# Two mixture-of-experts feed-forward layers around a multi-head retention layer

A Trainium2 kernel in raw Bass, and a series of changes to it. Each change is traced through the code, then its result is given.

The kernel runs a feed-forward layer, a retention layer and a second feed-forward layer over 8,192 tokens, with one hand-written instruction stream per engine. Each feed-forward layer normalises rows into `xn`, scores them, scatters them to expert slots in DRAM by indirect DMA, and runs 56 jobs: 16 shared-expert tiles and 40 routed jobs, 20 for each half of the tokens. TensorE transposes and multiplies, ScalarE rounds weights and activations to the high part, VectorE makes the low part, chooses experts and combines results, Pool issues scatters and gathers, and SP issues most loads. Many buffers share bytes: weight staging, `w_up2`, `w_down1`, `big1` and the retention buffers all lie over bytes that other tensors use at other times. Producers, consumers and reuse of bytes are ordered by semaphore counts and each engine's program order.

## The inputs

The reference program's inputs, by name, type and shape:

~~~text
L0_attn_x: float32 [32, 256, 128]
L0_attn_W_qk: float32 [128, 256]
L0_attn_b_qk: float32 [256]
L0_attn_W_v: float32 [128, 256]
L0_attn_b_v: float32 [256]
L0_attn_W_g: float32 [128, 256]
L0_attn_b_g: float32 [256]
L0_attn_W_o: float32 [256, 128]
L0_attn_b_o: float32 [128]
L0_ffn_Wfc_s: float32 [128, 512]
L0_ffn_bfc_s: float32 [512]
L0_ffn_Wproj_s: float32 [512, 128]
L0_ffn_bproj_s: float32 [128]
L0_ffn_Wr: float32 [128, 8]
L0_ffn_Wfc: float32 [8, 128, 512]
L0_ffn_bfc: float32 [8, 512]
L0_ffn_Wproj: float32 [8, 512, 128]
L0_ffn_bproj: float32 [8, 128]
~~~

## The kernel

This version passes the check below. Parts that the changes do not touch are left out, as marked.

~~~python
import math
from contextlib import ExitStack
import numpy as np
import concourse.bass as bass
from concourse import mybir
F32 = mybir.dt.float32
F32R = mybir.dt.float32r
U32 = mybir.dt.uint32
I32 = mybir.dt.int32
ALU = mybir.AluOpType
ACT = mybir.ActivationFunctionType
AX = mybir.AxisListType
ds = bass.ds
P = 128
SEQ = 256
TB = SEQ // P
HEADS, KD, VD = 16, 8, 16
VB = HEADS * VD
HID = 512
NE = 8
EX = NE + 1
JOB = 512
SUB = JOB // P
CH = HID // P
TOKENS = 32 * SEQ
SEQS = TOKENS // SEQ
BLOCKS = TOKENS // P
HALF = BLOCKS // 2
TILES = TOKENS // JOB
GRAIN = JOB // 2
MOST = TOKENS // 2 // GRAIN
PAIR_JOBS = NE // 2
HALF_JOBS = -(-(TOKENS // GRAIN + NE - 1) // 2)
ENTRIES = HALF_JOBS + PAIR_JOBS
JOBS = 2 * HALF_JOBS
LN_EPS = 1e-5
RMS_EPS = float(np.finfo(np.float32).eps)
DENOM_LO, DENOM_HI = 1.0, 50000.0
UP_RING, G_RING = 3, 8
PAIRS = HEADS // 2
QUADS, A_RING = HEADS // 4, 2
ROUTE, PLACE = 12, 42
HALF_TILES = TILES // 2
UP_SETS, STAGES = 3, 3
TURN_AT, SPLIT_AT, COUNT_AT, PLACE_AT = 1, 4, 15, 17
ROUTING_STEPS = {12: 4, 13: 5, 14: 5, 16: 1, 18: 12, 19: 12, 20: 12}
SHARED_FIRST = (16, 13)
CAUSAL = 3 * P
ROW = 2 * HID
C_ID, C_BEFORE, C_IOTA = 0, P, 2 * P
C_LOWER = C_IOTA + NE
C_FULL = C_LOWER + NE * NE
C_EVEN = C_FULL + MOST
C_ENTRY = C_EVEN + PAIR_JOBS
C_END = C_ENTRY + 2 * ENTRIES
def job_order():
    shared = [("shared", t) for t in range(TILES)]
    pairs, whole = ([[("routed", HALF_JOBS * half + k) for k in ks] for half in range(2)]
                    for ks in (range(PAIR_JOBS), range(PAIR_JOBS, HALF_JOBS)))
    routed_order = []
    for half in range(2):
        for i, pair in enumerate(pairs[half]):
# ... lines 63 to 66 left out
    for layer in range(2):
        order = shared[:SHARED_FIRST[layer]] + routed_order + shared[SHARED_FIRST[layer]:]
        for at, (kind, k) in enumerate(order):
            routed = kind == "routed"
            pair = routed and k % HALF_JOBS < PAIR_JOBS
            sets = range(sets_before, sets_before + (2 if pair else 1 if routed else 0))
            entry = ENTRIES * (k // HALF_JOBS) + (2 * (k % HALF_JOBS) if pair else k % HALF_JOBS + PAIR_JOBS)
# ... lines 74 to 78 left out
            sets_before += len(sets)
    return jobs
def set_users(jobs):
    return {s: (job, i) for job in jobs for i, s in enumerate(job["sets"])}
def down_schedule(jobs):
    users, slots, last = set_users(jobs), {}, -1
    for s, (job, i) in sorted(users.items()):
# ... lines 86 to 89 left out
        last = at
    return slots
def ffn_programs(nc, m):
    sb, pb, sem = m["placed"]("ffn", m["region"]), m["bank"], m["sem"]
# ... lines 94 to 99 left out
    eps, half_neg, euler, egap = m["eps"], m["half_neg"], m["euler"], m["egap"]
    xn = sb("xn", [P, BLOCKS, P])
    again = m["placed"]("ffn_again", m["region"])
    w_up = [again("w_up2", [P, 2, HID], F32R)]
    w_down = [sb("w_down0", [P, 2, HID], F32R), again("w_down1", [P, 2, HID], F32R)]
    big_odd = again("big1", [P, 4 * JOB])
    w_up = [sb(f"w_up{i}", [P, 2, HID], F32R) for i in range(2)] + w_up
    big_even = m["placed"]("ffn_big", m["region"] + 4 * (BLOCKS * P + 6 * HID))("big0", [P, 4 * JOB])
    h = [sb(f"h{i}", [P, 2 * JOB]) for i in range(4)]
    const, ones = sb("const", [P, C_END]), sb("ones", [P, P])
# ... lines 110 to 116 left out
    logits = sb("logits", [P, HALF, NE])
    gap, egap1 = sb("gap", [P, BLOCKS]), sb("egap1", [P, BLOCKS])
    best = [sb(f"best{i}", [P, HALF]) for i in range(2)]
    number, total, counts = sb("number", [P, HALF]), sb("total", [P, NE]), sb("counts", [P, NE])
    parts_of, start, end = (sb(n, [P, 2, NE]) for n in ("parts_of", "start", "end"))
    first_slot, whole_slots, shift = (sb(n, [P, NE]) for n in ("first_slot", "whole_slots", "shift"))
    pairs, above = sb("pairs", [P, 2, NE, NE]), sb("above", [P, PAIR_JOBS])
    pad, over, slot_f = sb("pad", [P, 1]), sb("over", [P, ENTRIES]), sb("slot_f", [P, BLOCKS])
    expert, table = sb("expert", [P, ENTRIES]), sb("table", [P, 2 * ENTRIES], I32)
    x_hi, x_lo = sb("x_hi", [P, JOB], F32R), sb("x_lo", [P, JOB], F32R)
# ... lines 127 to 130 left out
    y_sb, y_rows = xf[0], sb("y_rows", [P, SUB, P])
    staging = m["placed"]("ffn_stage", m["region"] + 4 * BLOCKS * P)
    stage = [staging(f"stage{i}", [P, ROW])[:] for i in range(STAGES)]
    up_ps = [pb(i) for i in range(UP_RING)]
    y_ps, t_ps, b_ps = pb(3), pb(4), pb(5)
    turn_ps, r_ps = pb(6), pb(7)
    logits_ps, counts_ps, total_ps = r_ps[:, 0:HALF * NE], r_ps[0:BLOCKS, HALF * NE:HALF * NE + NE], r_ps[:, HALF * NE + NE:HALF * NE + 2 * NE]
    loaded_x = [sem(f"loaded_x{i}") for i in range(3)]
    loaded_small, loaded_const = sem("loaded_small"), sem("loaded_const")
    loaded_w = [sem(f"loaded_w{i}") for i in range(STAGES)]
    w_hi_done, w_lo_done = sem("w_hi_done"), sem("w_lo_done")
    cleared, stored, preset = [sem(f"cleared{i}") for i in range(2)], sem("stored"), sem("preset")
    var_eps1, rstd1_done, shift_done = sem("var_eps1"), sem("rstd1_done"), sem("shift_done")
    stats_step, var_eps, rstd_done, xn_done = sem("stats_step"), sem("var_eps"), sem("rstd_done"), sem("xn_done")
    xn_turned, xf_done, logits_done = sem("xn_turned"), sem("xf_done"), sem("logits_done")
    route, gap_done, egap_done, gate_step = sem("route"), sem("gap_done"), sem("egap_done"), sem("gate_step")
    counted, placed, totalled = sem("counted"), sem("placed"), sem("totalled")
    table_done, slots_done = sem("table_done"), sem("slots_done")
    x_loaded = [sem(f"x_loaded{i}") for i in range(2)]
    x_turned, x_hi_done, x_lo_done = sem("x_turned"), sem("x_hi_done"), sem("x_lo_done")
    up_ready, down_ready = [sem(f"up_ready{i}") for i in range(UP_SETS)], sem("down_ready")
    up_done, gelu_done, hi_done, lo_done = sem("up_done"), sem("gelu_done"), sem("hi_done"), sem("lo_done")
    down_half, y_taken, y_turned = sem("down_half"), sem("y_taken"), sem("y_turned")
    rows_done, y_stored, x_updated = sem("rows_done"), m["y_stored"], sem("x_updated")
    scattered, gathered, combined = [sem(f"scattered{i}") for i in range(2)], m["gathered"], sem("combined")
    STATS = 2 * SUB
    counted_here = {"updates": 0, "combined": 0}
    def rows_of(dram, job):
        at = SUB * (job["k"] % HALF_JOBS)
        return dram[job["half"]][:, at:at + SUB, :]
    def up_weights_at(s):
        return 48 * (s // UP_SETS + 1)
    def norms_over(layer):
        return {"scattered": 16 * BLOCKS * (layer + 1), "turned": JOBS * layer + TILES * layer + HALF_TILES}
    def gathers(layer, half):
        first = BLOCKS * (2 * layer + half)
        return range(first, first + BLOCKS)
    def block_and_choice(k):
        return k // BLOCKS % 2 * HALF + k % BLOCKS // 2, k % 2
    def sync_const(sp):
        sp.dma_start(const[:], m["const_dram"]).then_inc(loaded_const, 16)
    def sync_load(sp):
        sp.dma_start(x[:, 0:2 * SUB, :], m["x_dram"][:, 0:2 * SUB, :]).then_inc(loaded_x[0], 16)
        sp.dma_start(ident, m["ident_dram"]).then_inc(loaded_small, 16)
        sync_const(sp)
        for dst, src in ((wr[:], m["wr_dram"]), (biases[:], m["bias_dram"])):
            sp.dma_start(dst, src).then_inc(loaded_small, 16)
        sp.dma_start(x[:, 2 * SUB:HALF, :], m["x_dram"][:, 2 * SUB:HALF, :]).then_inc(loaded_x[1], 16)
        sync_weights(sp, 0)
        sp.dma_start(x[:, HALF:, :], m["x_dram"][:, HALF:, :]).then_inc(loaded_x[2], 16)
        sync_clear(sp, 0)
        for e in range(1, STAGES):
            sync_weights(sp, e)
        sync_clear(sp, 1)
        for e in range(STAGES, EX):
            sync_weights(sp, e)
        sp.wait_ge(w_lo_done, EX)
    def sync_weights(sp, e):
        if e >= STAGES:
            sp.wait_ge(w_lo_done, e - STAGES + 1)
        up, down = m["w_dram"][e]
        sp.dma_start(stage[e % STAGES][:, 0:HID], up).then_inc(loaded_w[e % STAGES], 16)
        sp.dma_start(stage[e % STAGES][:, HID:].rearrange("p (c n) -> p c n", c=CH), down).then_inc(loaded_w[e % STAGES], 16)
    def sync_clear(sp, half):
        if half == 0:
            sp.wait_ge(preset, 2)
        for t in range(HALF_JOBS):
            sp.dma_start(m["x_slots"][half][:, SUB * t:SUB * (t + 1), :], y_rows[:]).then_inc(cleared[half], 16)
    def load_job(sp, job):
        ordinal = job["ordinal"]
        if ordinal >= 2:
            sp.wait_ge(x_turned, routed_jobs[ordinal - 2]["n"] + 1)
        sp.wait_ge(scattered[job["half"]], 16 * BLOCKS * (job["layer"] + 1))
        sp.dma_start(xj[ordinal % 2][:], rows_of(m["x_slots"], job)).then_inc(x_loaded[ordinal % 2], 16)
    def place_up(sp, job):
        sp.wait_ge(table_done, 2 * job["layer"] + job["half"] + 1)
        for at, s in enumerate(job["sets"]):
            e = sp.value_load(table[0:1, job["entry"] + at:job["entry"] + at + 1], min_val=1, max_val=NE)
            if s >= UP_SETS:
                sp.wait_ge(gelu_done, CH * (users[s - UP_SETS][0]["n"] + 1))
            if s % UP_SETS == 2:
                sp.wait_ge(scattered[0], norms_over(job["layer"])["scattered"])
                sp.wait_ge(x_turned, norms_over(job["layer"])["turned"])
            for i, part in enumerate((w_hi, w_lo)):
                sp.dma_start(w_up[s % UP_SETS][:, i, :].bitcast(F32), part[:, ds(e, 1), 0:HID].squeeze(1).bitcast(F32))\
                  .then_inc(up_ready[s % UP_SETS], 16)
            sp.dma_start(bias_up[s % UP_SETS][:], biases[:, ds(e, 1), 0:CH].squeeze(1)).then_inc(up_ready[s % UP_SETS], 16)
    def sync_jobs(sp, layer):
        for job in of_layer[layer]:
            if job["routed"]:
                load_job(sp, job)
                place_up(sp, job)
    def sync_store(sp, half):
        for t in range(half * TILES // 2, (half + 1) * TILES // 2):
            sp.wait_ge(combined, gathers(1, half)[0] + 2 * SUB * (t - half * TILES // 2 + 1))
            sp.wait_ge(x_updated, TILES + t + 1)
            sp.dma_start(m["out_dram"][:, SUB * t:SUB * (t + 1), :], x[:, SUB * t:SUB * (t + 1), :]).then_inc(stored, 16)
    def sync_end(sp):
        sp.wait_ge(stored, 16 * TILES)
        for half in range(2):
            sp.wait_ge(cleared[half], 16 * HALF_JOBS)
        sp.wait_ge(y_stored, 16 * 2 * JOBS)
    def turn_rows(pe, layer, t):
        at = TILES * layer + t
        pe.wait_ge(xn_done, SUB * (at + 1))
        in_head = t < HALF_TILES
        back = 2 if in_head else 1
        if at >= back:
            pe.wait_ge(xf_done, at - back + 1)
        if t == HALF_TILES:
            pe.wait_ge(slots_done, 2 * layer + 1)
        bank = t_ps if in_head and t % 2 == 0 else turn_ps
        for j in range(SUB):
            last = pe.transpose(bank[:, j * P:(j + 1) * P], xn[:, SUB * t + j, :], ident)
        last.then_inc(xn_turned, 1)
    def score_rows(pe, layer, t):
        pe.wait_ge(xf_done, TILES * layer + t + 1)
        if t == HALF_TILES:
            pe.wait_ge(route, PLACE * 2 * layer + ROUTE + 3)
        for j in range(SUB):
            cols = slice((SUB * (t % HALF_TILES) + j) * NE, (SUB * (t % HALF_TILES) + j + 1) * NE)
            last = pe.matmul(logits_ps[:, cols], xf[t % 2 if t < HALF_TILES else 1][:, j * P:(j + 1) * P], wr[:], start=True, stop=True)
        last.then_inc(logits_done, 1)
    def count_rows(pe, q):
        chosen = chosen_of(q)
        pe.wait_ge(loaded_const, 16 * (q // 2 + 1))
        pe.wait_ge(route, PLACE * q + ROUTE)
        for e in range(NE):
            last = pe.matmul(counts_ps[:, e:e + 1], chosen[:, e, :], ones[:, 0:1], start=True, stop=True)
        last.then_inc(counted, 1)
    def place_rows(pe, q):
        chosen, ahead = chosen_of(q), ahead_of(q)
        pe.wait_ge(route, PLACE * q + ROUTE + 2)
        pe.matmul(total_ps, ones[0:BLOCKS, :], counts[0:BLOCKS, :], start=True, stop=True).then_inc(totalled, 1)
        pe.matmul(turn_ps, before, chosen.rearrange("p e c -> p (e c)"), start=True, stop=False)
        pe.matmul(turn_ps, ones[0:BLOCKS, :], ahead.rearrange("p e c -> p (e c)"), start=False, stop=True).then_inc(placed, 1)
    def tensor_route(pe, layer):
        if layer == 0:
# ... lines 269 to 286 left out
    def shares(job):
        return [slice(i * GRAIN, (i + 1) * GRAIN) for i in range(2)] if job["pair"] else [slice(0, JOB)]
    def tensor_jobs(pe, layer):
        def turn(job):
            if job["routed"]:
                pe.wait_ge(x_loaded[job["ordinal"] % 2], 16 * (job["ordinal"] // 2 + 1))
            else:
                pe.wait_ge(xn_done, SUB * (TILES * layer + job["k"] + 1))
            for j in range(SUB):
                rows = xj[job["ordinal"] % 2][:, j, :] if job["routed"] else xn[:, SUB * job["k"] + j, :]
                last = pe.transpose(t_ps[:, j * P:(j + 1) * P], rows, ident)
            last.then_inc(x_turned, 1)
        def up(job):
            n = job["n"]
# ... lines 301 to 359 left out
    def take_turned(act, layer, t):
        at = TILES * layer + t
        act.wait_ge(xn_turned, at + 1)
        in_head = t < HALF_TILES
        back = 2 if in_head else 1
        if at >= back:
            act.wait_ge(logits_done, at - back + 1)
        act.activation(xf[t % 2 if in_head else 1][:], t_ps if in_head and t % 2 == 0 else turn_ps, ACT.Copy).then_inc(xf_done, 1)
    def round_weights(act, e):
        act.wait_ge(loaded_w[e % STAGES], 32 * (e // STAGES + 1))
        act.activation(w_hi[:, e, :], stage[e % STAGES], ACT.Copy).then_inc(w_hi_done, 1)
    def scalar_route(act, layer):
        if layer == 0:
            act.wait_ge(loaded_small, 48)
        for t in range(HALF_TILES):
            take_turned(act, layer, t)
            if layer == 0 and t == 3:
                round_weights(act, 0)
    def scalar_between(act, layer, i):
        t = HALF_TILES + i
        if t < TILES:
            act.wait_ge(shift_done, layer + 1)
            for j in range(SUB):
                n = SUB * t + j
                act.activation(xn[:, n, :], x[:, n, :], ACT.Identity, bias=shifted[:, n - HALF:n - HALF + 1],
                               scale=rstd1[:, n - HALF:n - HALF + 1]).then_inc(xn_done, 1)
        t = HALF_TILES + i - TURN_AT - 1
        if HALF_TILES <= t < TILES:
            take_turned(act, layer, t)
        if layer == 0 and 1 <= i - SPLIT_AT < EX:
            round_weights(act, i - SPLIT_AT)
    def scalar_jobs(act, layer):
        def take_x(job):
            n = job["n"]
            act.wait_ge(x_turned, n + 1)
            if n:
                act.wait_ge(up_done, CH * n)
            act.activation(x_hi[:], t_ps, ACT.Copy).then_inc(x_hi_done, 1)
        def place_down(s):
            job, at = users[s]
            act.wait_ge(table_done, 2 * layer + job["half"] + 1)
            if layer == 0:
                act.wait_ge(w_lo_done, EX)
            if s % 2:
                act.wait_ge(scattered[0], norms_over(layer)["scattered"])
                act.wait_ge(x_turned, norms_over(layer)["turned"])
            e = act.value_load(table[0:1, job["entry"] + at:job["entry"] + at + 1], min_val=1, max_val=NE)
            if s >= 2:
                act.wait_ge(y_taken, users[s - 2][0]["n"] + 1)
            for i, part in enumerate((w_hi, w_lo)):
                act.activation(w_down[s % 2][:, i, :], part[:, ds(e, 1), HID:].squeeze(1), ACT.Copy)
            act.activation(bias_down[s % 2][:], biases[:, ds(e, 1), CH:CH + 1].squeeze(1), ACT.Copy).then_inc(down_ready, 1)
        def hidden(job):
            n = job["n"]
            bias = [bias_up[s % UP_SETS][:] for s in job["sets"]] or [biases[:, 0, 0:CH]]
            for c in range(CH):
                if c % 2 == 0 and n >= 2:
                    act.wait_ge(lo_done, 2 * n - 3 + c // 2)
                act.wait_ge(up_done, CH * n + c + 1)
                to = h[2 * (n % 2) + c // 2][:, (c % 2) * JOB:(c % 2 + 1) * JOB]
                for cols, added in zip(shares(job), bias):
# ... lines 421 to 449 left out
        for i, job in enumerate(mine):
# ... lines 451 to 453 left out
            if i + 1 < len(mine):
                take_x(mine[i + 1])
            if i >= 2 and mine[i - 2]["routed"]:
                take_rows(mine[i - 2])
            scalar_between(act, layer, i)
# ... lines 459 to 467 left out
    def vector_preset(dve):
        dve.memset(half_neg[:], -0.5)
        dve.memset(eps[:], LN_EPS)
        dve.memset(euler[:], float(np.e))
        dve.memset(y_rows[:], 0.0).then_inc(preset, 2)
        dve.wait_ge(loaded_small, 48)
    def chosen_of(q):
        return (big_odd if q % 2 else big_even)[:, 0:JOB].rearrange("p (e c) -> p e c", e=NE)
    def ahead_of(q):
        return (big_odd if q % 2 else big_even)[0:BLOCKS, JOB:2 * JOB].rearrange("p (e c) -> p e c", e=NE)
    def row_stats(dve, layer, t):
        at, scaled = TILES * layer + t, HALF_TILES * layer + t
        if layer == 0:
            dve.wait_ge(loaded_x[0 if t < 2 else 1 if t < HALF_TILES else 2], 16)
        if t < HALF_TILES and scaled >= 2:
            dve.wait_ge(rstd_done, scaled - 1)
        for j in range(SUB):
            dve.bn_stats(stats[t % 2][:, j, :], x[:, SUB * t + j, :]).then_inc(stats_step, 1)
        dve.wait_ge(stats_step, STATS * at + SUB)
        for j in range(SUB):
            to = mv[t % 2][:, j, :] if t < HALF_TILES else mv1[:, SUB * (t - HALF_TILES) + j, :]
            dve.bn_aggr(to, stats[t % 2][:, j, :]).then_inc(stats_step, 1)
    def split_weights(dve, e):
        dve.wait_ge(w_hi_done, e + 1)
        dve.tensor_tensor(w_lo[:, e, :], stage[e % STAGES], w_hi[:, e, :].bitcast(F32), ALU.subtract).then_inc(w_lo_done, 1)
    def vector_between(dve, layer, i, routing):
        if layer == 0 and 2 <= i - SPLIT_AT < EX + 1:
            split_weights(dve, i - SPLIT_AT - 1)
        for _ in range(ROUTING_STEPS.get(i, 0)):
            next(routing, None)
    def choose_and_place(dve, q):
        layer, half = q // 2, q % 2
        base = PLACE * q
        big = big_odd if half else big_even
        chosen, ahead = chosen_of(q), ahead_of(q)
        equal, key = (big[:, 2 * JOB + i * HALF * NE:2 * JOB + (i + 1) * HALF * NE].rearrange("p (n e) -> p n e", e=NE) for i in range(2))
        slot_part = big[:, 2 * JOB:3 * JOB].rearrange("p (e c) -> p e c", e=NE)
        beyond = big[:, JOB:2 * JOB].rearrange("p (e c) -> p e c", e=NE)
        passed = big[:, 3 * JOB:3 * JOB + NE * MOST].rearrange("p (n m) -> p n m", m=MOST)
        ended = big[:, 3 * JOB + NE * MOST:3 * JOB + NE * MOST + 2 * ENTRIES * NE].rearrange("p (j w e) -> p j w e", w=2, e=NE)
        wide = [P, HALF, NE]
        iota = const[:, C_IOTA:C_IOTA + NE].unsqueeze(1).to_broadcast(wide)
        if half:
            dve.wait_ge(scattered[0], norms_over(layer)["scattered"])
            dve.wait_ge(x_turned, norms_over(layer)["turned"])
            dve.wait_ge(slots_done, q)
        else:
            dve.memset(ones[:], 1.0)
            dve.wait_ge(loaded_const, 16 * (layer + 1))
        dve.wait_ge(logits_done, TILES * layer + HALF_TILES * (half + 1))
        dve.tensor_copy(logits[:].rearrange("p n e -> p (n e)"), logits_ps).then_inc(route, 1)
        yield
        for k in range(2):
            one_hot = chosen.rearrange("p e (k n) -> p k n e", k=2)[:, k]
            dve.wait_ge(route, base + 6 * k + 1)
            dve.tensor_reduce(best[k][:], logits[:], AX.X, ALU.max).then_inc(route, 1)
            yield
            dve.wait_ge(route, base + 6 * k + 2)
            dve.tensor_tensor(equal, logits[:], best[k][:].unsqueeze(2).to_broadcast(wide), ALU.is_equal).then_inc(route, 1)
            yield
# ... lines 528 to 543 left out
        dve.wait_ge(counted, q + 1)
        dve.tensor_copy(counts[0:BLOCKS, :], counts_ps).then_inc(route, 1)
        spread = [BLOCKS, NE, BLOCKS]
        dve.tensor_tensor(ahead, counts_ps.unsqueeze(2).to_broadcast(spread), before[0:BLOCKS, 0:BLOCKS].unsqueeze(1).to_broadcast(spread),
                          ALU.mult).then_inc(route, 1)
        yield
# ... lines 550 to 636 left out
        dve.wait_ge(route, base + 30)
        dve.tensor_copy(slot[:, half * BLOCKS:(half + 1) * BLOCKS], slot_f[:]).then_inc(slots_done, 1)
    def vector_route(dve, layer):
        for t in range(HALF_TILES):
# ... lines 641 to 655 left out
    def normalise(dve, layer, t):
        dve.wait_ge(rstd_done, HALF_TILES * layer + t + 1)
        for j in range(SUB):
            dve.tensor_scalar(xn[:, SUB * t + j, :], x[:, SUB * t + j, :], mv[t % 2][:, j, 0:1], rstd[t % 2][:, j:j + 1],
                              ALU.subtract, ALU.mult).then_inc(xn_done, 1)
# ... lines 661 to 669 left out
    def combine(dve, k):
        n, choice = block_and_choice(k)
        dve.wait_ge(gathered[k % G_RING], 16 * (k // G_RING + 1))
        dve.wait_ge(x_updated, counted_here["updates"])
        if choice:
            dve.wait_ge(combined, k)
        dve.scalar_tensor_tensor(x[:, n, :], ring[:, k % G_RING, :], gate[:, choice, n:n + 1], x[:, n, :],
                                 ALU.mult, ALU.add).then_inc(combined, 1)
        counted_here["combined"] = k + 1
    def vector_jobs(dve, layer, meanwhile):
        def split_x(job):
            n = job["n"]
            dve.wait_ge(x_hi_done, n + 1)
            dve.tensor_tensor(x_lo[:], t_ps, x_hi[:].bitcast(F32), ALU.subtract).then_inc(x_lo_done, 1)
# ... lines 684 to 692 left out
        def update(job):
            t = job["k"]
            dve.wait_ge(y_turned, job["n"] + 1)
            if counted_here["combined"]:
                dve.wait_ge(combined, counted_here["combined"])
            rows = x[:, SUB * t:SUB * (t + 1), :].rearrange("p j c -> p (j c)")
            dve.scalar_tensor_tensor(rows, b_ps, 0.5, rows, ALU.mult, ALU.add).then_inc(x_updated, 1)
            counted_here["updates"] += 1
        mine, routing = of_layer[layer], choose_and_place(dve, 2 * layer + 1)
        split_x(mine[0])
        for i, job in enumerate(mine):
            if i + 1 < len(mine):
                split_x(mine[i + 1])
            if i >= 2 and not mine[i - 2]["routed"]:
                update(mine[i - 2])
            split_h(job, 0)
# ... lines 709 to 711 left out
        for job in mine[-2:]:
            if not job["routed"]:
                update(job)
    def row_scale(pool, layer, t):
        at, scaled = TILES * layer + t, HALF_TILES * layer + t
        pool.wait_ge(stats_step, STATS * (at + 1))
        if scaled:
            pool.wait_ge(rstd_done, scaled)
        pool.tensor_tensor(veps[:], mv[t % 2][:, :, 1], eps[:], ALU.add).then_inc(var_eps, 1)
        pool.wait_ge(var_eps, scaled + 1)
        if at >= 2:
            pool.wait_ge(xn_done, SUB * (at - 1))
        pool.tensor_tensor(rstd[t % 2][:], veps[:], half_neg[:], ALU.pow).then_inc(rstd_done, 1)
    def pool_route(pool, layer):
        if layer == 0:
            pool.wait_ge(preset, 1)
        for t in range(HALF_TILES):
            row_scale(pool, layer, t)
        pool.wait_ge(stats_step, STATS * TILES * (layer + 1))
        if layer:
            pool.wait_ge(xn_done, SUB * TILES * layer)
        pool.tensor_tensor(veps1[:], mv1[:, :, 1], eps[:, 0:1].to_broadcast([P, HALF]), ALU.add).then_inc(var_eps1, 1)
        pool.wait_ge(var_eps1, layer + 1)
        pool.tensor_tensor(rstd1[:], veps1[:], half_neg[:, 0:1].to_broadcast([P, HALF]), ALU.pow).then_inc(rstd1_done, 1)
    def slots_of(half, k):
        col = half * BLOCKS + (k % 2) * HALF + k // 2
        return bass.IndirectOffsetOnAxis(ap=slot[:, col:col + 1], axis=0)
    def pool_scatter(pool, q):
        layer, half = q // 2, q % 2
        pool.wait_ge(slots_done, q + 1)
        pool.wait_ge(xn_done, SUB * (TILES * layer + HALF_TILES * (half + 1)))
        if layer == 0:
            pool.wait_ge(cleared[half], 16 * HALF_JOBS)
        for k in range(BLOCKS):
            pool.indirect_dma_start(m["x_slot_rows"][half], slots_of(half, k), xn[:, half * HALF + k // 2, :], None)\
                .then_inc(scattered[half], 16)
        rows = slice(half * HALF, (half + 1) * HALF)
        pool.wait_ge(gap_done, q + 1)
        pool.tensor_tensor(egap[:, rows], euler[:, rows], gap[:, rows], ALU.pow).then_inc(egap_done, 1)
    def pool_gather(pool, k):
        layer, half = k // (2 * BLOCKS), k // BLOCKS % 2
        pool.wait_ge(y_stored, 16 * (JOBS * layer + HALF_JOBS * (half + 1)))
        if k >= G_RING:
            pool.wait_ge(combined, k - G_RING + 1)
        pool.indirect_dma_start(ring[:, k % G_RING, :], None, m["y_slot_rows"][half], slots_of(half, k % BLOCKS))\
            .then_inc(gathered[k % G_RING], 16)
    return {"sync_const": sync_const, "sync_load": sync_load, "sync_jobs": sync_jobs, "sync_store": sync_store, "sync_end": sync_end,
            "tensor_route": tensor_route, "tensor_jobs": tensor_jobs, "scalar_route": scalar_route, "scalar_jobs": scalar_jobs,
            "vector_preset": vector_preset, "vector_route": vector_route, "vector_gates": vector_gates, "combine": combine,
            "vector_jobs": vector_jobs, "pool_route": pool_route, "pool_scatter": pool_scatter, "pool_gather": pool_gather,
            "gathers": gathers}
def retention_programs(nc, m):
    sb, pb = m["placed"]("ret", m["region"]), m["bank"]
    def sem(n):
        return m["sem"]("ret_" + n)
    seqs = SEQS
    x, ident = m["x"], m["ident"][:]
# ... lines 769 to 817 left out
    scored, mask_done, off_done, mixed = sem("scored"), sem("mask_done"), sem("off_done"), sem("mixed")
    abs_done, summed = sem("abs_done"), sem("summed")
    sums_taken, sums_turned = sem("sums_taken"), sem("sums_turned")
    r_evicted, r_back, r_taken, square_done = sem("r_evicted"), sem("r_back"), sem("r_taken"), sem("square_done")
    norm_step, root_done, r_gated, norm_applied = sem("norm_step"), sem("root_done"), sem("r_gated"), sem("norm_applied")
    gated_turned, gated_t_done, out_done, x_updated = sem("gated_turned"), sem("gated_t_done"), sem("out_done"), sem("x_updated")
    jobs_over = 16 * JOBS
    STATS, NORM = 2 * TB, 4
    def first(b):
        return b == 0
    def after(b, n):
        return b > n
    def before_end(b, n):
        return b < seqs - n
    def sync_load(sp):
        for dst, src in ((w_qk[:], m["w_qk_dram"]), (w_vg, m["w_vg_dram"]), (bqk[:], m["b_qk_dram"]),
                         (decay[:].rearrange("p k t -> p (k t)"), m["decay_dram"]),
                         (bvg[:], m["b_vg_dram"].partition_broadcast(P)), (mask[:], m["mask_dram"]),
                         (wo[:], m["w_o_dram"]), (bo[:], m["b_o_dram"].partition_broadcast(P))):
            sp.dma_start(dst, src).then_inc(loaded, 16)
    def sync(sp):
        def spread(b, par):
            sp.wait_ge(lo_done, b + 1)
            if not first(b):
                sp.wait_ge(qk_loaded, 16 * b)
            for copy in range(4):
                src = parts[:].bitcast(F32).rearrange("p k h t -> p (k h) t")
                of_q, of_k = copy // 2, 2 + copy % 2
                sp.dma_start(m["qk_copies"][:, copy], src[:, of_q:of_k + 1:of_k - of_q, :]).then_inc(qk_spread, 16)
            sp.wait_ge(qk_spread, 64 * (b + 1))
            if after(b, 1):
# ... lines 849 to 852 left out
    def tensor(pe):
        def turn(b):
            pe.wait_ge(xn_done, TB * (b + 1))
            if isinstance(b, int) and b == 1:
                pe.wait_ge(g_done, 1)
            elif not first(b):
# ... lines 859 to 870 left out
        def project_rows(par, cols, done):
            for j in range(TB):
                hi, lo = (part[par][:, j * P:(j + 1) * P] for part in (x_hi, x_lo))
                pe.matmul(p_ps[:, j, :], hi, wvg_hi[:, cols], start=True, stop=False)
                pe.matmul(p_ps[:, j, :], hi, wvg_lo[:, cols], start=False, stop=False)
                last = pe.matmul(p_ps[:, j, :], lo, wvg_hi[:, cols], start=False, stop=True)
            last.then_inc(done, 1)
# ... lines 878 to 885 left out
        def project_g(b, par):
            pe.wait_ge(v_done, b + 1)
            project_rows(par, slice(VB, 2 * VB), g_projected)
# ... lines 889 to 941 left out
        def turn_sums(b):
            pe.wait_ge(sums_taken, b + 1)
            pe.wait_ge(square_done, b + 1)
            for j in range(TB):
                last = pe.transpose(t_ps[:, j * P:(j + 1) * P], sums[:, j * P:(j + 1) * P], ident)
            last.then_inc(sums_turned, 1)
# ... lines 948 to 958 left out
        def project_out(b):
            pe.wait_ge(gated_t_done, b + 1)
            for j in range(TB):
                for k in range(VB // P):
                    last = pe.matmul(t_ps[:, j * P:(j + 1) * P], gated_t[:, k * SEQ + j * P:k * SEQ + (j + 1) * P],
                                     wo[:, k, :], start=(k == 0), stop=(k == VB // P - 1))
            last.then_inc(out_done, 1)
# ... lines 966 to 1029 left out
    def scalar_prepare(act):
        act.wait_ge(loaded, 128)
        act.activation(wqk_hi[:], w_qk[:], ACT.Copy).then_inc(split_hi, 1)
        act.activation(wvg_hi[:], w_vg, ACT.Copy).then_inc(split_hi, 1)
    def scalar(act):
        def take_x(b, par):
            act.wait_ge(xn_turned, b + 1)
            act.activation(x_hi[par][:], p_ps[:, 0, :], ACT.Copy).then_inc(x_hi_done, 1)
        def round_qk(b):
            act.wait_ge(f_done, b + 1)
            if not first(b):
                act.wait_ge(qk_spread, 64 * b)
            act.activation(parts[:, :, 0, :], f[:], ACT.Copy).then_inc(hi_done, 1)
        def take_off(b, p):
            act.wait_ge(mask_done, PAIRS * b + p + 1)
            heads = slice(2 * (p % 2), 2 * (p % 2) + 2)
            act.activation(masked[p // 2][:, heads, 2 * P:3 * P], s_ps[:, p % 2, :, 3 * P:4 * P], ACT.Copy).then_inc(off_done, 1)
        def magnitudes(b, q):
            act.wait_ge(off_done, PAIRS * b + 2 * q + 2)
            if not first(b) or q >= A_RING:
                act.wait_ge(summed, QUADS * b + q - A_RING + 1)
            act.activation(absed[q % A_RING][:], masked[q][:], ACT.Abs).then_inc(abs_done, 1)
        def evict_r(b):
            act.wait_ge(mixed, 2 * (b + 1))
            if not first(b):
                act.wait_ge(r_back, b)
            act.activation(r_turned[:], r_ps, ACT.Copy).then_inc(r_evicted, 1)
# ... lines 1057 to 1064 left out
        def take_sums(b):
            act.wait_ge(summed, QUADS * (b + 1))
            if not first(b):
                act.wait_ge(sums_turned, b)
            act.activation(sums[:], a_ps[:, 0:SEQ], ACT.Copy).then_inc(sums_taken, 1)
        def take_gated(b):
            act.wait_ge(gated_turned, b + 1)
            if before_end(b, 1):
                act.wait_ge(norm_step, NORM * (b + 1) + 3)
            act.activation(gated_t[:], t_ps, ACT.Copy).then_inc(gated_t_done, 1)
# ... lines 1075 to 1143 left out
        def split_x(b, par):
            dve.wait_ge(x_hi_done, b + 1)
            dve.tensor_tensor(x_lo[par][:], p_ps[:, 0, :], x_hi[par][:].bitcast(F32), ALU.subtract).then_inc(x_lo_done, 1)
        def fold_decay(b):
            dve.wait_ge(qk_projected, b + 1)
            if not first(b):
                dve.wait_ge(lo_done, b)
            for k in range(2):
                last = dve.scalar_tensor_tensor(f[:, k, :], p_ps[:, k, :], bqk[:, k:k + 1], decay[:, k, :], ALU.add, ALU.mult)
            last.then_inc(f_done, 1)
        def split_qk(b):
            dve.wait_ge(hi_done, b + 1)
            dve.tensor_tensor(parts[:, :, 1, :], f[:], parts[:, :, 0, :].bitcast(F32), ALU.subtract).then_inc(lo_done, 1)
# ... lines 1157 to 1165 left out
        def take_g(b, par):
            dve.wait_ge(g_projected, b + 1)
            if after(b, 1):
                dve.wait_ge(r_gated, b - 1)
            dve.tensor_tensor(gates[par][:], p_ps, bvg[:, VB:2 * VB].unsqueeze(1).to_broadcast([P, TB, VB]), ALU.add)\
               .then_inc(g_done, 1)
# ... lines 1172 to 1198 left out
        def norm_apply(b, par):
            wide = r_sb[par][:].rearrange("p (h d) -> p h d", d=VD)
            dve.wait_ge(r_gated, b + 1)
            dve.wait_ge(root_done, b + 1)
            dve.tensor_tensor(wide, wide, ssum[:].unsqueeze(2).to_broadcast([P, TB * HEADS, VD]), ALU.mult)\
               .then_inc(norm_applied, 1)
        def update(b):
            dve.wait_ge(out_done, b + 1)
            dve.wait_ge(bias_added, b + 1)
            rows = x[:, ds(TB * b, TB), :].rearrange("p j c -> p (j c)")
            dve.tensor_tensor(rows, t_ps[:, 0:SEQ], rows, ALU.add).then_inc(x_updated, 1)
# ... lines 1210 to 1261 left out
        def prep_rstd(b):
            pool.wait_ge(stats_step, STATS * (b + 1))
            if not first(b):
                pool.wait_ge(xn_done, TB * b)
            pool.tensor_tensor(veps[:], mv[:, :, 1], eps[:], ALU.add).then_inc(var_eps, 1)
            pool.wait_ge(var_eps, b + 1)
            pool.tensor_tensor(rstd[:], veps[:], half_neg[:], ALU.pow).then_inc(rstd_done, 1)
        def add_bias(b):
            pool.wait_ge(xn_done, TB * (b + 1))
            rows = x[:, ds(TB * b, TB), :]
            pool.tensor_tensor(rows, rows, bo[:].unsqueeze(1).to_broadcast([P, TB, P]), ALU.add).then_inc(bias_added, 1)
        def apply_gates(b, par):
            pool.wait_ge(r_taken, b + 1)
            pool.wait_ge(g_done, b + 1)
            flat = r_sb[par][:].rearrange("p (j c) -> p j c", j=TB)
            pool.tensor_tensor(flat, flat, gates[par][:], ALU.mult).then_inc(r_gated, 1)
        def root(b):
            pool.wait_ge(norm_step, NORM * (b + 1))
            pool.tensor_tensor(ssum[:], ssum[:], power[:], ALU.pow).then_inc(root_done, 1)
# ... lines 1281 to 1307 left out
def build(nc, x, const, mask, decay, w_qk, b_qk, w_vg, b_vg, w_o, b_o, wfc_s, wproj_s, wr, wfc, wproj, biases,
          x_slots, y_slots, qk_copies, out):
    ctx = ExitStack()
    with ctx:
        def sb(n, shape, dt=F32):
            return ctx.enter_context(nc.sbuf_tensor(n, shape, dt))
        def sem(n):
            return ctx.enter_context(nc.semaphore(n))
        psum = ctx.enter_context(nc.psum_tensor("psum", [P, 8, 512], F32))
        def bank(k, count=1):
            return psum[:, k:k + count, :].rearrange("p k c -> p (k c)")
        def placed(prefix, start):
            at = [start]
            def allocate(n, shape, dt=F32):
                t = nc.alloc_sbuf_tensor_at(f"{prefix}_{n}", shape, dt, offset=at[0])
                at[0] += -(-4 * math.prod(shape[1:]) // 32) * 32
                assert at[0] <= nc.sbuf_top, (prefix, n, at[0], nc.sbuf_top)
                return t
            return allocate
        m = {
# ... lines 1328 to 1333 left out
            "eps": sb("eps", [P, SUB]), "half_neg": sb("half_neg", [P, SUB]), "euler": sb("euler", [P, BLOCKS]),
            "egap": sb("egap", [P, BLOCKS]),
            "x_dram": x.rearrange("(n p) c -> p n c", p=P), "out_dram": out.rearrange("(n p) c -> p n c", p=P),
            "const_dram": const, "ident_dram": const[:, C_ID:C_ID + P], "wr_dram": wr, "bias_dram": biases,
# ... lines 1338 to 1349 left out
        def spread(ks, i, start, each):
            return ks[max(0, (i - start) * each):max(0, (i - start + 1) * each)]
        @block.sync
        def _(sp):
# ... lines 1354 to 1364 left out
        def _(pe):
            ffn["tensor_route"](pe, 0)
            ffn["tensor_jobs"](pe, 0)
            ret["tensor"](pe)
            ffn["tensor_route"](pe, 1)
            ffn["tensor_jobs"](pe, 1)
        @block.scalar
        def _(act):
            ffn["scalar_route"](act, 0)
            ffn["scalar_jobs"](act, 0)
            ret["scalar_prepare"](act)
            ret["scalar"](act)
            ffn["scalar_route"](act, 1)
            ffn["scalar_jobs"](act, 1)
        @block.vector
        def _(dve):
            def in_jobs(layer):
                first_gather = TILES + HALF_JOBS + 4
                last_gather = TILES + JOBS + 3
                def meanwhile(i):
                    i += TILES - SHARED_FIRST[layer]
                    if i == first_gather:
                        ffn["vector_gates"](dve, 2 * layer)
                        ffn["vector_gates"](dve, 2 * layer + 1)
                    for k in spread(gathers(layer, 0), i, first_gather, 4):
                        ffn["combine"](dve, k)
                    if layer == 1:
                        for k in spread(gathers(1, 1), i, last_gather, 5):
                            ffn["combine"](dve, k)
                            remaining.remove(k)
                return meanwhile
            def in_retention(b, p):
                for k in spread(gathers(0, 1), 2 * b + p - 1, 0, 2) if p in (1, 2) else ():
                    ffn["combine"](dve, k)
            remaining = list(gathers(1, 1))
            ffn["vector_preset"](dve)
# ... lines 1401 to 1410 left out
            def in_retention(b, place):
                for k in gathers(0, 1)[4 * (b + 1) + place:4 * (b + 1) + (4 if place == 2 else place + 1)]:
                    ffn["pool_gather"](pool, k)
# ... lines 1414 to 1427 left out
def causal_mask():
    tri = np.triu(np.ones((P, P)))
    return np.concatenate([tri, tri], axis=1).astype(np.float32)
def decay_factors():
    gamma = (1.0 - 2.0 ** (-5.0 - np.arange(HEADS)))[:, None]
    at = np.arange(SEQ)[None, :]
    scale = np.sqrt((1.0 - gamma ** (at + 1)) / (1.0 - gamma))
    both = np.stack([gamma ** (at - P) / scale, gamma ** (P - at)], axis=1)
    return np.repeat(both, KD, axis=0).reshape(P, 2 * SEQ).astype(np.float32)
# ... lines 1437 to 1450 left out
def kernel(L0_attn_x, L0_attn_W_qk, L0_attn_b_qk, L0_attn_W_v, L0_attn_b_v, L0_attn_W_g, L0_attn_b_g,
# ... lines 1452 to 1478 left out
    for name, a in arrays.items():
        a = np.ascontiguousarray(a)
        feeds[f"in_{name}"] = a
        args.append(nc.dram_tensor(f"in_{name}", a.shape, mybir.dt.from_np(a.dtype), kind="ExternalInput").ap())
    for name in ("x_slots", "y_slots"):
        args.append([nc.dram_tensor(f"{name}{half}", (HALF_JOBS * JOB, P), F32).ap() for half in range(2)])
    args.append(nc.dram_tensor("qk_copies", (4 * P, 2 * SEQ), F32).ap())
    args.append(nc.dram_tensor("out", feeds["in_x"].shape, F32, kind="ExternalOutput").ap())
# ... lines 1487 to 1490 left out
~~~

## The check

Each version is built for the chip and then run in the instruction-level simulator with its race detector on. The run must end, and the outputs must be finite and agree with the reference within bounds. A version can fail by a data race (a PSUM bank conflict among them), a semaphore race, a deadlock, NaN or inf, wrong values, a read of memory that it has not written, or a refusal by the build. The simulator fills memory that was never written with NaN and refuses most reads of bytes that still belong to an earlier tile.

## Change 1, to the kernel above

~~~diff
--- before.py
+++ after.py
@@ -42,9 +42,9 @@
 ROUTE, PLACE = 12, 42
 HALF_TILES = TILES // 2
 UP_SETS, STAGES = 3, 3
-TURN_AT, SPLIT_AT, COUNT_AT, PLACE_AT = 1, 4, 15, 17
+TURN_AT, SPLIT_AT, COUNT_AT, PLACE_AT = 1, 1, 15, 17
 ROUTING_STEPS = {12: 4, 13: 5, 14: 5, 16: 1, 18: 12, 19: 12, 20: 12}
-SHARED_FIRST = (16, 13)
+SHARED_FIRST = (13, 13)
 CAUSAL = 3 * P
 ROW = 2 * HID
 C_ID, C_BEFORE, C_IOTA = 0, P, 2 * P
@@ -148,6 +148,7 @@
     table_done, slots_done = sem("table_done"), sem("slots_done")
     x_loaded = [sem(f"x_loaded{i}") for i in range(2)]
     x_turned, x_hi_done, x_lo_done = sem("x_turned"), sem("x_hi_done"), sem("x_lo_done")
+    m["x_turned"] = x_turned
     up_ready, down_ready = [sem(f"up_ready{i}") for i in range(UP_SETS)], sem("down_ready")
     up_done, gelu_done, hi_done, lo_done = sem("up_done"), sem("gelu_done"), sem("hi_done"), sem("lo_done")
     down_half, y_taken, y_turned = sem("down_half"), sem("y_taken"), sem("y_turned")
@@ -830,6 +831,7 @@
     def before_end(b, n):
         return b < seqs - n
     def sync_load(sp):
+        sp.wait_ge(m["x_turned"], TILES + JOBS)
         for dst, src in ((w_qk[:], m["w_qk_dram"]), (w_vg, m["w_vg_dram"]), (bqk[:], m["b_qk_dram"]),
                          (decay[:].rearrange("p k t -> p (k t)"), m["decay_dram"]),
                          (bvg[:], m["b_vg_dram"].partition_broadcast(P)), (mask[:], m["mask_dram"]),
~~~

The change moves the layer-0 weight rounding and split three steps earlier, starts layer 0's routed jobs after 13 shared jobs, and makes the retention `sync_load` wait on `x_turned`. Two things are to be checked: whether all `EX` increments of `w_lo_done` can occur before any engine's wait for them blocks their producers, and whether `x_turned` at `TILES + JOBS` covers every read of bytes those loads overwrite.

In layer 0 `scalar_between` rounds experts 1 to 8 in steps 2 to 9, and `vector_between` splits them in steps 3 to 10; `scalar_route` rounds expert 0 earlier. Steps 0 to 12 are shared jobs, whose `turn` waits on `xn_done`; SP issues the loads of `x` behind it before its first wait for a split. SP issues all nine weight loads before `sp.wait_ge(w_lo_done, EX)`, the first three without waiting for a split and each later one after the split three experts back. ACT's wait is in `place_down`, which serves routed sets. The first routed job is step 13, four steps after the last rounding and three after the last split, the distances that 12 and 13 had to 16. No producer stands behind a wait.

`turn` increments `x_turned` once per job, and layer 0 has 16 + 40 = 56. TensorE completes in program order, so 56 follows the transposes of shared tiles 13 to 15, now jobs 53 to 55. Scatters from `xn` ended earlier, since SP's `load_job` awaits 1,024 for its half. `w_up2` and `w_down1` serve routed jobs, which now end at job 52 instead of 55, while the loads only move later.

Verdict: it passes the check.

Result: the version passed the check.

## Change 2, on top of change 1

~~~diff
--- before.py
+++ after.py
@@ -42,6 +42,7 @@
 ROUTE, PLACE = 12, 42
 HALF_TILES = TILES // 2
 UP_SETS, STAGES = 3, 3
+IN_FLIGHT = 4
 TURN_AT, SPLIT_AT, COUNT_AT, PLACE_AT = 1, 1, 15, 17
 ROUTING_STEPS = {12: 4, 13: 5, 14: 5, 16: 1, 18: 12, 19: 12, 20: 12}
 SHARED_FIRST = (13, 13)
@@ -744,6 +745,8 @@
         if layer == 0:
             pool.wait_ge(cleared[half], 16 * HALF_JOBS)
         for k in range(BLOCKS):
+            if k >= IN_FLIGHT:
+                pool.wait_ge(scattered[half], 16 * (BLOCKS * layer + k - IN_FLIGHT + 1))
             pool.indirect_dma_start(m["x_slot_rows"][half], slots_of(half, k), xn[:, half * HALF + k // 2, :], None)\
                 .then_inc(scattered[half], 16)
         rows = slice(half * HALF, (half + 1) * HALF)
~~~

The change makes `pool_scatter` wait, from the fifth scatter of each half onward, for a count on the single `scattered[half]` semaphore before issuing the next. Two things are to be checked: whether each intermediate value of `scattered[half]` awaited there is determined while several scatters can still increment it, and whether the thresholds in layer 1 count on correctly from the `BLOCKS` scatters of layer 0.

In layer 0, half 0, Pool issues scatters 0 to 3 with no wait between them, each adding 16 to `scattered[0]`. At `k` = 4 the new line waits for 16 · (0 + 4 − 4 + 1) = 16, while the four scatters can bring the count to 64. The Trainium skill's page "DMA: Bandwidth & Descriptors" says that a DMA's engines finish independently and that increments of later DMAs can fill an earlier one's count. A count of 16 may thus be met by scatter 0 or by a later one, and the wait names no definite event. That is a semaphore race at this first intermediate wait.

In layer 1 the threshold at `k` = 4 is 16 · (64 + 1) = 1,040, and layer 0 has left 1,024, so the numbering carries on correctly. Yet 68 scatters, worth 1,088, have been issued there, and the same ambiguity holds.

These waits only throttle Pool, and `load_job` still awaits the full 1,024 per layer, so a chip's data would not be harmed. The check nevertheless fails a semaphore race.

Verdict: it fails with a semaphore race.

Result: the version failed with a semaphore race.

~~~text
SemaphoreRace: Pool (I-27341) waits for semaphore $160 scattered0 >= 16, which can be met by Pool (I-27329) (incremented it to 16) and also by Pool (I-27338) (incremented it to 64): on hardware the wait may pass after either.
~~~

## Change 3, to the kernel above

~~~diff
--- before.py
+++ after.py
@@ -743,6 +743,8 @@
         if layer == 0:
             pool.wait_ge(cleared[half], 16 * HALF_JOBS)
         for k in range(BLOCKS):
+            if half == 0 and k % 5 == 3 and k // 5 < HALF_TILES:
+                row_scale(pool, layer, HALF_TILES + k // 5)
             pool.indirect_dma_start(m["x_slot_rows"][half], slots_of(half, k), xn[:, half * HALF + k // 2, :], None)\
                 .then_inc(scattered[half], 16)
         rows = slice(half * HALF, (half + 1) * HALF)
@@ -1382,7 +1384,6 @@
                 first_gather = TILES + HALF_JOBS + 4
                 last_gather = TILES + JOBS + 3
                 def meanwhile(i):
-                    i += TILES - SHARED_FIRST[layer]
                     if i == first_gather:
                         ffn["vector_gates"](dve, 2 * layer)
                         ffn["vector_gates"](dve, 2 * layer + 1)
~~~

The change calls `row_scale` for the second-half tiles between first-half scatters in `pool_scatter`, and drops the `TILES - SHARED_FIRST[layer]` shift of `i` in `meanwhile`. Two things are to be checked: whether the unshifted steps still combine all of `gathers(layer, 0)` within the job loop, and whether the waits on `rstd_done` and `var_eps` still match the increments made across both layers.

The job loop has 16 + 40 = 56 steps, 0 to 55. `first_gather` is 16 + 20 + 4 = 40, and `spread` hands out four of the 64 gathers per step, so steps 40 to 55 take all of `gathers(layer, 0)`. For layer 0 the dropped shift was zero, and for layer 1 the combines come three steps later. This place holds.

In layer 0, `pool_route` calls `row_scale` for eight tiles, and `pool_scatter` now adds tiles 8 to 15, so `var_eps` and `rstd_done` both reach 16. `row_scale` still counts `scaled = HALF_TILES * layer + t`. For layer 1, tile 0, that is 8: Pool issues the add that writes `veps` and then waits for `var_eps` at 9, already passed in layer 0. The `pow` that reads `veps` is therefore not synchronised with that add, which is a data race.

`normalise` has a second fault: in layer 1 it waits for `rstd_done` from 9 on, also stale. Either one is a data race.

Verdict: it fails with a data race.

Result: the version failed with a data race.

~~~text
RaceCondition: Single-core race (core 0)
READ(ffn_veps_71) without proper synchronization with prior op WRITE(ffn_veps_71) which is Pool instruction #458, but this READ is only synchronized with Pool instructions through #457.
Prior Instruction I-28782 :  PL TensorTensor wait:S[rstd_done]>=8 out=[dt.float32@ffn_veps_71_set:[[4, 128], [1, 4]]] in=[dt.float32@ffn_mv0_69_set+1:[[8, 128], [2, 4]], dt.float32@eps_set:[[4, 128], [1, 4]]] op=AluOpType.add  update:S[var_eps]++1
Current Instruction I-28785 :  PL TensorTensor wait:S[xn_done]>=60 out=[dt.float32@ffn_rstd0_72_set:[[4, 128], [1, 4]]] in=[dt.float32@ffn_veps_71_set:[[4, 128], [1, 4]], dt.float32@half_neg_set:[[4, 128], [1, 4]]] op=AluOpType.pow  update:S[rstd_done]++1
~~~
